# A change to a kernel

A Trainium2 kernel in Tile. Each change is traced through the code before it is run; then its result is given, and at the end why.

## The inputs

From the reference program:

~~~python
kernel_name = 'mk_adaln_d1_jaxref_r4_f4c4b8'
_drawn_inputs = setup_inputs
def setup_inputs(seed: int=0):
    np.random.seed(seed)
    _w = jnp.asarray
    def _L0_attn_setup():
        import jax, jax.numpy as jnp
        import numpy as np
        B, N, D_IN, D_OUT, H = (2, 512, 256, 256, 16)
        HEAD_DIM = D_OUT // H
        key = jax.random.key(seed)
        ks = jax.random.split(key, 8)
        s = 0.02
        return {'x': jax.random.normal(ks[0], (B, N, D_IN), dtype=jnp.float32), 'Wq': jax.random.normal(ks[1], (D_IN, D_OUT), dtype=jnp.float32) * s, 'Wk': jax.random.normal(ks[2], (D_IN, D_OUT), dtype=jnp.float32) * s, 'Wv': jax.random.normal(ks[3], (D_IN, D_OUT), dtype=jnp.float32) * s, 'Wo': jax.random.normal(ks[4], (D_OUT, D_OUT), dtype=jnp.float32) * s, 'bo': jnp.zeros((D_OUT,), dtype=jnp.float32), 'w': jax.random.uniform(ks[5], (H,), dtype=jnp.float32), 'v': jax.random.uniform(ks[6], (H,), dtype=jnp.float32)}
    _L0_attn_in = _L0_attn_setup()
    def _L0_ffn_setup():
        import jax, jax.numpy as jnp
        import numpy as np
        B, S, D = (4, 1024, 256)
        DD = 4 * D
        N_EXPERTS = 8
        CAPACITY = 1.0
        LN_EPS = 1e-05
        key = jax.random.key(seed)
        ks = jax.random.split(key, 8)
        s1 = 1.0 / np.sqrt(D)
        s2 = 1.0 / np.sqrt(DD)
        return {'x': jax.random.normal(ks[0], (B, S, D), jnp.float32), 'gate_w': jax.random.normal(ks[1], (N_EXPERTS, D), jnp.float32) * 0.02, 'ln_w': jnp.ones((D,), jnp.float32), 'ln_b': jnp.zeros((D,), jnp.float32), 'fc1s': jax.random.normal(ks[2], (N_EXPERTS, DD, D), jnp.float32) * s1, 'b1s': jax.random.normal(ks[3], (N_EXPERTS, DD), jnp.float32) * s1, 'fc2s': jax.random.normal(ks[4], (N_EXPERTS, D, DD), jnp.float32) * s2, 'b2s': jax.random.normal(ks[5], (N_EXPERTS, D), jnp.float32) * s2}
    _L0_ffn_in = _L0_ffn_setup()
    _L0_c = _w((lambda *s: np.random.randn(*s).astype(np.float32) * 0.05)(2, 256))
    _L0_wmod = _w((lambda *s: np.random.randn(*s).astype(np.float32) * 0.05)(256, 6 * 256) * 256 ** (-0.5))
    _d = {'L0_attn_x': _L0_attn_in['x'], 'L0_attn_Wq': _L0_attn_in['Wq'], 'L0_attn_Wk': _L0_attn_in['Wk'], 'L0_attn_Wv': _L0_attn_in['Wv'], 'L0_attn_Wo': _L0_attn_in['Wo'], 'L0_attn_bo': _L0_attn_in['bo'], 'L0_attn_w': _L0_attn_in['w'], 'L0_attn_v': _L0_attn_in['v'], 'L0_ffn_gate_w': _L0_ffn_in['gate_w'], 'L0_ffn_ln_w': _L0_ffn_in['ln_w'], 'L0_ffn_ln_b': _L0_ffn_in['ln_b'], 'L0_ffn_fc1s': _L0_ffn_in['fc1s'], 'L0_ffn_b1s': _L0_ffn_in['b1s'], 'L0_ffn_fc2s': _L0_ffn_in['fc2s'], 'L0_ffn_b2s': _L0_ffn_in['b2s'], 'L0_c': _L0_c, 'L0_wmod': _L0_wmod}
    _x0 = _d['L0_attn_x']
    _d['L0_attn_x'] = jax.random.normal(jax.random.fold_in(jax.random.key(seed), 1), (2, 2048, 256), dtype=_x0.dtype)
    del _x0
    return _d
def setup_inputs(seed=0):
    import zlib
    import numpy as np
    out = dict(_drawn_inputs(seed))
    spreads = {'L0_attn_bo': (0.0, 0.322), 'L0_ffn_ln_w': (1.0, 0.6), 'L0_ffn_ln_b': (0.0, 2.0)}
    factors = {'L0_attn_Wq': 8.0,
     'L0_attn_Wk': 8.0,
     'L0_attn_Wv': 8.0,
     'L0_attn_Wo': 8.0,
     'L0_attn_w': 8.0,
     'L0_attn_v': 8.0,
     'L0_ffn_b1s': 49.429,
     'L0_ffn_b2s': 64.0}
    for name, (base, spread) in spreads.items():
        noise = np.random.default_rng([zlib.crc32(name.encode()), seed]).standard_normal(out[name].shape)
        drawn = base * np.exp(spread * noise) if base else spread * noise
        out[name] = jnp.asarray(drawn.astype(out[name].dtype))
    for name, factor in factors.items():
        out[name] = (out[name] * factor).astype(out[name].dtype)
    return out
~~~

## The kernel

This version passes the check below. Parts that the changes do not touch are left out, as marked.

~~~python
from contextlib import ExitStack
import concourse.bass as bass
import concourse.tile as tile
from concourse import mybir
from concourse.bass import ds, ts
from concourse.masks import make_identity
from concourse._compat import with_exitstack
FP = mybir.dt.float32
BF = mybir.dt.bfloat16
HP = mybir.dt.float16
I32 = mybir.dt.int32
AF = mybir.ActivationFunctionType
# ... lines 13 to 16 left out
P = 128
B = 2
N = 2048
D = 256
H = 16
HD = D // H
RG = 4
HG = 2
VW = HD + 1
NQ = N // P
NT = B * NQ
NTOK = B * N
DC = D // P
E = 8
DF = 4 * D
FC = DF // P
CAP = NTOK // E
NS = CAP // P
# ... lines 35 to 38 left out
ZW = D + E
MASKED = -3.0e38
FAR = 1024.0
def bcast_rows(row: bass.AP, n: int) -> bass.AP:
    return row.rearrange("(o d) -> o d", o=1).broadcast_to([n, row.shape[0]])
def backwards(t: bass.AP, first: int, n: int) -> bass.AP:
    return bass.AP(tensor=t.tensor, offset=t.offset + first, ap=[list(t.ap[0]), [-1, n]])
def col(v: bass.AP) -> bass.AP:
# ... lines 47 to 52 stand in the diff
    def start(self):
        self.pe = self.dve = self.act = self.pool = 0.0
# ... lines 55 to 60 stand in the diff
        return self.next
    def two_banks(self) -> float:
        return sorted(self.free)[1]
    def mode(self, m: str):
        if m != self.now:
            self.pe += self.SWITCH
            self.now = m
    def scored(self, ns: list) -> float:
# ... lines 69 to 75 stand in the diff
        self.sc = self.dve - 30
# ... lines 77 to 101 stand in the diff
                self.free[self.next] = self.act + 100
        if dve:
# ... lines 104 to 109 stand in the diff
    tc: tile.TileContext,
    x: bass.AP,
    wq: bass.AP,
    wk: bass.AP,
    wv: bass.AP,
    wo: bass.AP,
    bo: bass.AP,
# ... lines 117 to 125 left out
    cT: bass.AP,
    wmod: bass.AP,
    out: bass.AP,
):
# ... lines 130 to 132 left out
    cst = ctx.enter_context(tc.tile_pool(name="cst", bufs=1))
    dram = ctx.enter_context(tc.tile_pool(name="dram", bufs=1, space=DRAM))
    rhat_d = dram.tile([H, RW], FP, name="rhat_d")
    z_d = dram.tile([NTOK, ZW], FP, name="z_d")
    q_d = [[dram.tile([P, 512], FP, name=f"q_d_{b}_{i}") for i in range(HG * 4)] for b in range(B)]
    k_d = [[dram.tile([P, 512], FP, name=f"k_d_{b}_{i}") for i in range(HG * 4)] for b in range(B)]
    v_d = [[dram.tile([512, 8 * VW], FP, name=f"v_d_{b}_{i}") for i in range(HG * 4)] for b in range(B)]
    ident = cst.tile([P, P], FP, name="ident")
    make_identity(nc, ident)
# ... lines 142 to 145 left out
    gw_sb = cst.tile([P, DC, E], FP, name="gw_sb")
    lnw_sb = cst.tile([P, DC], FP, name="lnw_sb")
    lnb_sb = cst.tile([P, DC], FP, name="lnb_sb")
    modr = cst.tile([P, B, 4, D], FP, name="modr")
    modc = cst.tile([P, 2, DC, B], FP, name="modc")
    gabo = cst.tile([P, B, D], FP, name="gabo")
    logits = cst.tile([P, NT, E], FP, name="logits")
    actx = ctx.enter_context(ExitStack())
    aw = actx.enter_context(tc.tile_pool(name="aw", bufs=1))
    xin = actx.enter_context(tc.tile_pool(name="xin", bufs=2))
    stat = actx.enter_context(tc.tile_pool(name="stat", bufs=2))
    hTp = actx.enter_context(tc.tile_pool(name="hTp", bufs=1))
    ev_p = actx.enter_context(tc.tile_pool(name="ev_p", bufs=3))
    krp = actx.enter_context(tc.tile_pool(name="krp", bufs=2))
# ... lines 160 to 170 stand in the diff
    ps_sc = actx.enter_context(tc.tile_pool(name="ps_sc", bufs=1, space=PSUM))
    ps_tr = actx.enter_context(tc.tile_pool(name="ps_tr", bufs=1, space=PSUM))
    ps_av = actx.enter_context(tc.tile_pool(name="ps_av", bufs=1, space=PSUM))
    plan = Plan()
    def turned(shape: list, name: str):
        return ps_tr.tile(shape, FP, name=name, tag=f"tr{plan.bank()}")
    def rstd_of(dst: bass.AP, var: bass.AP, name: str):
        v = stat.tile(list(dst.shape), FP, name=f"rv_{name}", tag="rv")
        t = stat.tile(list(dst.shape), FP, name=f"rt_{name}", tag="rt")
        r = stat.tile(list(dst.shape), FP, name=f"rr_{name}", tag="rr")
        nc.gpsimd.tensor_scalar(v, var, EPS, None, ALU.add)
        nc.gpsimd.tensor_tensor(r, v, mhalf.broadcast_to(list(dst.shape)), ALU.pow)
        nc.gpsimd.tensor_tensor(t, r, r, ALU.mult)
        nc.gpsimd.tensor_tensor(t, t, v, ALU.mult)
        nc.gpsimd.tensor_scalar(t, t, -0.5, 1.5, ALU.mult, ALU.add)
        nc.gpsimd.tensor_tensor(dst, r, t, ALU.mult)
    def shift_of(rs: bass.AP, mean: bass.AP, name: str):
        nb = stat.tile(list(rs.shape), FP, name=f"nb_{name}", tag=f"nb{name[0]}")
        nc.gpsimd.tensor_tensor(nb, mean, rs, ALU.mult)
        nc.gpsimd.tensor_scalar(nb, nb, -1.0, None, ALU.mult)
        return nb
    wq_sb = aw.tile([P, DC, D], FP, name="wq_sb")
    wk_sb = aw.tile([P, DC, D], FP, name="wk_sb")
    wv_sb = aw.tile([P, DC, D], FP, name="wv_sb")
    wo_sb = aw.tile([P, B, HG, D], FP, name="wo_sb")
    cs = aw.tile([P, DC, B], FP, name="cs")
    wm = []
    def modulation(load_more):
        warm = stat.tile([P, 1], FP, name="warm")
# ... lines 200 to 216 left out
        for i, (w, w_sb) in enumerate(((wq, wq_sb), (wk, wk_sb), (wv, wv_sb))):
# ... lines 218 to 225 left out
        nc.scalar.activation(sg, ct, AF.Exp, scale=-1.0)
# ... lines 227 to 235 left out
        row = aw.tile([P, 1], I32, name="row")
        nc.gpsimd.iota(row, pattern=[[0, 1]], base=0, channel_multiplier=1)
        nc.vector.tensor_scalar(row, row, P // H - 1, None, ALU.bitwise_and)
        first = aw.tile([P, 1], FP, name="first")
# ... lines 240 to 248 left out
        nc.scalar.activation(rd, dist, AF.Exp, bias=vw[:, 0:1], scale=negw)
# ... lines 250 to 256 left out
        nc.sync.dma_start(
            out=bass.AP(
                tensor=r.tensor, offset=r.offset + P - 1, ap=[[RW, H], [RC, P // H], [1, RC]]
# ... lines 260 to 262 left out
        pc = turned([P, 2 * DC, B], "pc")
        for m in range(2 * DC):
            for k in range(DC):
                nc.tensor.matmul(
                    pc[:, m, :], lhsT=wm[0][:, k, ts(m, P)], rhs=cs[:, k, :],
                    start=(k == 0), stop=(k == DC - 1),
                )
        nc.vector.tensor_copy(modc[:, 0, :, :], pc[:, 0:DC, :])
        nc.vector.tensor_scalar(modc[:, 1, :, :], pc[:, DC : 2 * DC, :], 1.0, None, ALU.add)
    def late_loads():
        for i in (1, 2):
            nc.sync.dma_start(
                out=wm[i], in_=wmod[:, ts(i, 512)].rearrange("(c p) f -> p c f", p=P)
            )
        for h in range(H):
            nc.sync.dma_start(out=wo_sb[ts(h % 8, HD), 1, h // 8, :], in_=wo[ds(32 * h, HD), :])
        nc.sync.dma_start(out=gw_sb, in_=gate_wT.rearrange("(c p) e -> p c e", p=P))
        nc.sync.dma_start(out=lnw_sb, in_=ln_w.rearrange("(c p) -> p c", p=P))
        nc.sync.dma_start(out=lnb_sb, in_=ln_b.rearrange("(c p) -> p c", p=P))
        for b in range(B):
            nc.sync.dma_start(out=gabo[:, b, :], in_=bcast_rows(bo, P))
    def gates(b: int):
        s = {}
        def spread():
# ... lines 287 to 301 stand in the diff
            nc.vector.tensor_scalar(sgn, g, 0.0, 2.0, ALU.is_ge, ALU.mult)
# ... lines 303 to 316 stand in the diff
        def load():
            s["x"] = xin.tile([P, 4, D], FP, name=f"xt_{u}", tag="xt")
# ... lines 319 to 348 stand in the diff
                nc.tensor.transpose(tr[:, k, :], s["x"][:, k, ts(f, P)], ident)
            nc.scalar.activation(
# ... lines 351 to 390 stand in the diff
            nc.sync.dma_start(
                out=inputs[b, h][0][ds(32 * r, HD), ts(c, 512)],
                in_=k_d[b][h // 8 * 4 + c][ts(h % 8, HD), :],
            )
    def values(b: int, h: int, c: int):
        nc.sync.dma_start(
            out=inputs[b, h][2][:, ts(c, 16 * VW)].rearrange("p (k f) -> p k f", f=4 * VW),
            in_=v_d[b][h // 8 * 4 + c][:, ts(h // 4 % 2, 4 * VW)].rearrange(
# ... lines 399 to 401 left out
    def head_inputs(b: int, h: int, chunks=range(4)):
        kr = krp.tile([P, N], FP, name=f"kr_{b}_{h}", tag="kr")
        tb = tabp.tile([P, N], FP, name=f"tb_{b}_{h}", tag="tab")
        row = rhat_d[h, :]
        nc.sync.dma_start(
            out=tb, in_=bass.AP(tensor=row.tensor, offset=row.offset, ap=[[1, P], [1, N]])
        )
        if h % 4 == 0:
            vg = vgp.tile([P, NQ * 4 * VW + HD], FP, name=f"vg_{b}_{h}", tag="vg")
            nc.gpsimd.memset(vg[:, NQ * 4 * VW :], 0.0)
# ... lines 412 to 418 left out
    def queries(at: int):
        if at >= B * H * 4:
            return
        b, h, c = at // (H * 4), at // 4 % H, at % 4
        qr = qrp.tile([P, 512], FP, name=f"qr_{b}_{h}_{c}", tag="qr")
        for r in range(RG):
            nc.sync.dma_start(
                out=qr[ds(32 * r, HD), :], in_=q_d[b][h // 8 * 4 + c][ts(h % 8, HD), :]
            )
        qrs[b, h, c] = qr
    def epilogue(b: int, g: int, cx, last: bool):
        u = f"{b}_{g}"
        s = {}
        _, sb, cb1, gb = (modr[:, b, i, :] for i in range(4))
        tt = nc.vector.tensor_tensor if last else nc.gpsimd.tensor_tensor
        def load():
            s["x1"] = ep.tile([P, 4, D], FP, name=f"x1_{u}", tag="x1")
            nc.sync.dma_start(
                out=s["x1"], in_=xr[ds(b * N + g * 512, 512), :].rearrange("(k p) d -> p k d", p=P)
            )
            for k in range(4):
                nc.gpsimd.tensor_tensor(s["x1"][:, k, :], s["x1"][:, k, :], gabo[:, b, :], ALU.add)
            s["mv2"] = stat.tile([P, 4, 2], FP, name=f"mv2_{u}", tag="mv2")
            s["mv3"] = stat.tile([P, 4, 2], FP, name=f"mv3_{u}", tag="mv3")
# ... lines 443 to 448 stand in the diff
                nc.tensor.transpose(tr[:, f, :], cx[:, 4 * g + k, ts(f, P)], ident)
# ... lines 450 to 472 stand in the diff
                h2, x1, AF.Identity, bias=s["nb2"][:, k : k + 1], scale=s["rs2"][:, k : k + 1]
            )
            plan.small(0, 380, 0)
            tt(h2, h2, cb1, ALU.mult)
            tt(h2, h2, sb, ALU.add)
            base = ep.tile([P, D], FP, name=f"base_{u}_{k}", tag="row", bufs=3)
# ... lines 479 to 495 stand in the diff
                nc.tensor.matmul(
                    pg, lhsT=s["hT2"][:, f, :], rhs=gw_sb[:, f, :],
# ... lines 498 to 507 stand in the diff
                z, s["h2"][:, k, :], AF.Identity, bias=s["nb3"][:, k : k + 1],
# ... lines 509 to 522 stand in the diff
    inputs = {}
    qrs = {}
    ctxs = {}
    groups = {}
    sums = {}
    queues = [[] for _ in range(RG)]
    order = []
    live = []
    turns = []
    closing = []
    dividing = []
    undivided = []
# ... lines 535 to 540 stand in the diff
        kr, tb, _ = inputs[b, h]
        qr = qrs[b, h, qs[0] // 4]
        sc = ps_sc.tile([P, RG, 512], FP, name=f"sc_{i}", tag="sc")
        s = sp.tile([P, N], FP, name=f"s_{i}", tag="s")
        m = stat.tile([P, 4], FP, name=f"m_{i}", tag="m", bufs=SB)
        at, spans = 0, []
        for q in qs:
            w = P * (q + 1) // RG
            for r in range(RG):
                nc.tensor.matmul(
                    sc[:, r, ds(at, w)],
                    lhsT=qr[ds(32 * r, HD), ts(q % 4, P)],
                    rhs=kr[ds(32 * r, HD), ts(r, w)],
                    start=True, stop=True,
                )
            spans.append((q, at, w))
            at += w
        for j, (q, at, w) in enumerate(spans):
            n = RG * w
            rev = bass.AP(
                tensor=tb.tensor, offset=tb.offset + n - 1, ap=[list(tb.ap[0]), [-w, RG], [-1, w]]
            )
            nc.vector.tensor_tensor_reduce(
                out=s[:, ds(RG * at, n)].rearrange("p (r w) -> p r w", w=w),
                in0=sc[:, :, ds(at, w)], in1=rev, scale=1.0, scalar=0.0,
                op0=ALU.mult, op1=ALU.max, accum_out=m[:, j : j + 1],
            )
        for j, (q, at, w) in enumerate(spans):
            n = RG * w
# ... lines 570 to 580 left out
        turns.append(dict(i=i, s=s, blocks=blocks, at=0, ready=ready))
        live_of = turns[-1]
        live_of["left"] = len(blocks)
    def turn(kn: int):
        u = turns[0]
        b, h, qs = units[u["i"]]
        k0 = u["at"]
        kn = min(kn, len(u["blocks"]) - k0)
        if k0 == 0:
            u["pt"] = ptp.tile([P, 16, P], FP, name=f"pt_{u['i']}", tag="pt")
            live.append(u)
        banks = plan.turned(kn)
        trs = [
            ps_tr.tile([P, 8, TR], FP, name=f"tr_{u['i']}_{k0}_{a}", tag=f"tr{banks[a]}")
            for a in range(TH)
        ]
        for k in range(kn):
            for a in range(TH):
                nc.tensor.transpose(
                    trs[a][:, k, :], u["s"][ts(a, TR), ts(k0 + k, P)], ident[ts(a, TR), ts(a, TR)]
                )
        for a in range(TH):
            nc.scalar.activation(
                u["pt"][:, ds(k0, kn), ts(a, TR)], trs[a][:, :kn, :], AF.Exp
            )
        for k in range(k0, k0 + kn):
            q, kt = u["blocks"][k]
            g = q // 4
            if (b, h, g) not in groups:
                grp = dict(left=sum(4 * g + j + 1 for j in range(4)), id=(b, h, g))
                grp["slot"] = len(groups) % RG
                groups[b, h, g] = grp
                order.append(grp)
            j = q % 4 if h % 2 == 0 else 3 - q % 4
            queues[j].append((groups[b, h, g], q, kt, u, k, plan.act))
        u["at"] += kn
        if u["at"] == len(u["blocks"]):
            turns.pop(0)
# ... lines 619 to 622 left out
    def products(n: int, part: bool):
        plan.mode("av")
        for _ in range(n):
            ok = heads_of(plan.pe)
            if not ok or (len(ok) < RG and not part):
                break
            full = False
            for j in ok:
                grp, q, kt, u, k, _ = queues[j].pop(0)
                b, h, g = grp["id"]
                nc.tensor.matmul(
                    avb[ds(32 * j, 32), grp["slot"], :],
                    lhsT=inputs[b, h][2][:, ds((4 * kt + h % 4) * VW, 32)], rhs=u["pt"][:, k, :],
# ... lines 636 to 640 left out
                grp["left"] -= 1
                if grp["left"] == 0:
                    order.remove(grp)
                    full = True
                    grp["sb"] = avp.tile([P, P], FP, name=f"avs_{b}_{h}_{g}", tag="avs", bufs=3)
                    closing.append(grp)
            plan.product()
            if full:
                nc.scalar.copy(closing[-1]["sb"], avb[:, closing[-1]["slot"], :])
                closing[-1]["ready"] = plan.gathered()
                break
# ... lines 652 to 658 stand in the diff
            while len(undivided) == CSB or len(undivided) == CSB - 1 and not may_divide():
# ... lines 660 to 666 stand in the diff
        plan.small(150, 220, 0)
        sums[b, h][1] += 1
        if h == H - 1:
            dividing.append((b, h, [g]))
        elif sums[b, h][1] == 4:
            dividing.append((b, h, list(range(4))))
    def may_divide():
        return bool(dividing) and (dividing[0][0] == 0 or read[0] == NQ)
    def divide():
        b, h, gs = dividing.pop(0)
        if gs[-1] == 3:
            undivided.remove((b, h))
        if h == 0:
            ctxs[b] = cxp.tile([P, NQ, D], FP, name=f"ctx_{b}", tag="ctx")
        cs = sums[b, h][0]
        rc = avp.tile([P, NQ], FP, name=f"rc_{b}_{h}_{gs[0]}", tag="rc")
        g0, gn = gs[0], len(gs)
        nc.vector.reciprocal(
            rc[:, 0 : 4 * gn].rearrange("p (q o) -> p q o", o=1),
            cs[:, ds(4 * g0, 4 * gn), HD:VW],
        )
        o = ctxs[b][:, ds(4 * g0, 4 * gn), ts(h, HD)].rearrange("p (g j) f -> p g j f", j=4)
        if h % 2:
            o = bass.AP(
                tensor=o.tensor, offset=o.offset + 3 * D,
                ap=[list(o.ap[0]), list(o.ap[1]), [-D, 4], list(o.ap[3])],
            )
        nc.vector.tensor_tensor(
            o, cs[:, ds(4 * g0, 4 * gn), 0:HD].rearrange("p (g j) f -> p g j f", j=4),
            rc[:, 0 : 4 * gn].rearrange("p (g j o) -> p g j o", j=4, o=1)
            .broadcast_to([P, gn, 4, HD]),
            ALU.mult,
        )
# ... lines 700 to 705 stand in the diff
            t = plan.pe
            s_at = None
            if i < len(units) and (not turns or turns[0]["i"] > i - SB):
                s_at = plan.sc
                if i < len(PACKS):
                    s_at = max(s_at, there[units[i][2][-1] // 4])
            t_at = None
# ... lines 713 to 719 stand in the diff
                av_at = max([plan.av] + [x[5] for x in heads]) if len(heads) == RG else max(
                    plan.av, min(x[5] for x in heads)
                )
            c_at = closing[0]["ready"] if closing else None
            ats = [a for a in (s_at, t_at, av_at, c_at) if a is not None]
            if not ats:
# ... lines 726 to 735 stand in the diff
                for w in behind.pop(i, []):
                    w()
                if qs[0] % 4 == 0:
                    queries((b * H + h) * 4 + qs[0] // 4 + 2)
                if qs == [4, 5]:
                    nh = b * H + h + 1
                    if nh < B * H:
                        head_inputs(*divmod(nh, H))
# ... lines 744 to 755 stand in the diff
            ):
                kn = 8
                if room < 8 * 54 + 100:
                    kn = max(4, int((room - 100) / 54))
                turn(kn)
            elif av_at is not None and av_at <= t:
                products(max(1, min(4, int((room - 95) / 218))), part)
            elif c_at is not None and c_at <= t:
# ... lines 764 to 792 stand in the diff
        chunk(1)
        behind = {0: [lambda: chunk(2)], 1: [lambda: chunk(3), after_chunks]}
        attention()
    actx.close()
    rt = ctx.enter_context(tc.tile_pool(name="rt", bufs=1))
    small = ctx.enter_context(tc.tile_pool(name="small", bufs=2))
    wp = ctx.enter_context(tc.tile_pool(name="wp", bufs=2))
    fp = ctx.enter_context(tc.tile_pool(name="fp", bufs=2))
    ps_r = ctx.enter_context(tc.tile_pool(name="ps_r", bufs=2, space=PSUM))
    ps_t = ctx.enter_context(tc.tile_pool(name="ps_t", bufs=2, space=PSUM))
    ps_h = ctx.enter_context(tc.tile_pool(name="ps_h", bufs=2, space=PSUM))
    ps_o = ctx.enter_context(tc.tile_pool(name="ps_o", bufs=2, space=PSUM))
    def weights(e: int):
        w1 = wp.tile([P, DC, DF], FP, name=f"w1_{e}", tag="w1")
        nc.sync.dma_start(out=w1, in_=fc1T[e].rearrange("(c p) f -> p c f", p=P))
        w2 = wp.tile([P, FC, D], FP, name=f"w2_{e}", tag="w2")
        nc.sync.dma_start(out=w2, in_=fc2T[e].rearrange("(c p) d -> p c d", p=P))
        b2b = wp.tile([P, D], FP, name=f"b2b_{e}", tag="b2b")
# ... lines 811 to 816 left out
    score = rt.tile([P, NT, E], FP, name="score")
    nc.vector.tensor_tensor(
        score, logits, red.rearrange("p (t o) -> p t o", o=1).broadcast_to([P, NT, E]), ALU.subtract
    )
    nc.scalar.activation(score, score, AF.Exp)
# ... lines 822 to 852 left out
    SEG = 2 * E
# ... lines 854 to 887 left out
    run = rt.tile([P, SEG, NT], FP, name="run")
# ... lines 889 to 892 left out
    above = rt.tile([P, E, 1], FP, name="above")
# ... lines 894 to 903 left out
    slot = rt.tile([P, E, NT], FP, name="slot")
# ... lines 905 to 939 left out
    def expert(e: int, picked, w1, w2, b2b):
        idx, second, zs = picked
        yT = fp.tile([P, DC, CAP], FP, name=f"yT_{e}", tag="yT")
        for f in range(DC):
            tr = ps_t.tile([P, NS, P], FP, name=f"trf_{e}_{f}", tag="t")
# ... lines 945 to 950 left out
        hT = fp.tile([P, FC, CAP], FP, name=f"hT_{e}", tag="hT")
# ... lines 952 to 961 left out
        for s in range(NS):
# ... lines 963 to 966 left out
            gate = fp.tile([P, D], FP, name=f"gate_{e}_{s}", tag="gate")
# ... lines 968 to 971 left out
            po = ps_o.tile([P, D], FP, name=f"pof_{e}_{s}", tag="o")
            for f in range(FC):
                nc.tensor.matmul(
                    po, lhsT=hT[:, f, ts(s, P)], rhs=w2[:, f, :],
# ... lines 976 to 990 left out
    for e in range(E):
        now, w_now = picked, loaded
# ... lines 993 to 1000 left out
def kernel(**inputs):
# ... lines 1002 to 1026 left out
    for name, a in laid.items():
        a = np.ascontiguousarray(a)
        arrays[f"in_{name}_dram"] = a
        args.append(
            nc.dram_tensor(f"in_{name}_dram", a.shape, mybir.dt.from_np(a.dtype), kind="ExternalInput").ap()
        )
    args.append(nc.dram_tensor("out_0_dram", (B, N, D), FP, kind="ExternalOutput").ap())
# ... lines 1034 to 1037 left out
~~~

## The check

Each version is built for the chip and then run in the instruction-level simulator with its race detector on. The run must end, and the outputs must be finite and agree with the reference within bounds. A version can fail by a data race, a semaphore race, a deadlock, NaN or inf, wrong values, a read of memory that it has not written, or a refusal by the build. The simulator fills memory that was never written with NaN and refuses most reads of bytes that still belong to an earlier tile. Tile gives a tile its slot at its first write; tiles of one tag take their slots in the order in which the code first writes them, while other ready work may be reordered; a deadlock over slots is found when the kernel is built.

## Change 1, to the kernel above

~~~diff
--- before.py
+++ after.py
@@ -47,6 +47,8 @@
     return v.rearrange("(h o) -> h o", o=1)
 class Plan:
     SWITCH = 95
+    WINDOW = 3413
+    BUSY = 0.7
     def __init__(self):
         self.next = 0
         self.start()
@@ -55,6 +57,7 @@
         self.sc = self.av = 0.0
         self.free = [0.0, 0.0, 0.0]
         self.now = ""
+        self.log = []
     def bank(self) -> int:
         self.next = min(range(3), key=lambda i: self.free[i])
         self.free[self.next] = max(self.pe, self.free[self.next]) + 1
@@ -69,7 +72,7 @@
         self.mode("s")
         self.pe = max(self.pe, self.sc)
         for n in ns:
-            self.pe += max(0.417 * P * n, 4 * 54) + 30
+            self.run(max(0.417 * P * n, 4 * 54) + 30)
         self.dve = max(self.dve, self.pe + 130)
         for n in ns:
             self.dve += P * n / 0.96 + 190
@@ -77,25 +80,27 @@
         for n in ns:
             self.dve += P * n / 1.92 + 185
         self.pool = max(self.pool, self.dve) + 350 * len(ns)
-        return self.dve + 250
+        return self.dve + 150
     def turned(self, kn: int) -> list:
         self.mode("t")
         banks = sorted(range(3), key=lambda i: self.free[i])[:TH]
-        self.pe += 54 * kn + 50
+        self.run(54 * kn + 50)
         for a in banks:
             self.act = max(self.act + 10, self.pe + 130) + 61 * kn + 10
             self.free[a] = self.act + 150
         return banks
     def product(self):
-        self.pe = max(self.pe, self.av) + 218
+        self.pe = max(self.pe, self.av)
+        self.run(218)
     def gathered(self) -> float:
         self.act = max(self.act, self.pe + 150) + 250
         self.av = self.act + 100
         return self.av
-    def small(self, pe: float, act: float, dve: float):
+    def small(self, pe: float, act: float, dve: float) -> float:
         if pe:
-            self.mode("t")
-            self.pe += pe
+            self.mode("f")
+            self.pe = max(self.pe, self.free[self.next] - 1)
+            self.run(pe)
         if act:
             self.act = max(self.act, self.pe + 130) + act
             if pe:
@@ -104,6 +109,26 @@
             self.dve = max(self.dve, self.pe + 130) + dve if pe and not act else self.dve + dve
             if pe and not act:
                 self.free[self.next] = self.dve + 100
+        return (self.dve if dve else self.act if act else self.pe) + 150
+    def pooled(self, ns: float, start: float = 0.0) -> float:
+        self.pool = max(self.pool, start, self.dve if not start else 0.0) + ns
+        return self.pool + 150
+    def bank_free(self) -> float:
+        return min(self.free)
+    def run(self, ns: float):
+        self.log.append((self.pe, self.pe + ns))
+        self.pe += ns
+        while self.log and self.log[0][1] < self.pe - 2 * self.WINDOW:
+            self.log.pop(0)
+    def cold(self, gap: float) -> int:
+        end = self.pe + gap
+        busy = sum(max(0.0, b - max(a, end - self.WINDOW)) for a, b in self.log)
+        if self.bank_free() > self.pe + 50:
+            return 0
+        return int(min(self.BUSY * self.WINDOW - busy, gap - 150) / 109)
+    def warmed(self, n: int):
+        self.free[self.next] = self.pe + 1
+        self.run(109 * n)
 @with_exitstack
 def adaln_block_kernel(
     ctx: ExitStack,
@@ -160,11 +185,11 @@
     qrp = actx.enter_context(tc.tile_pool(name="qrp", bufs=3))
     vgp = actx.enter_context(tc.tile_pool(name="vgp", bufs=2))
     tabp = actx.enter_context(tc.tile_pool(name="tabp", bufs=2))
-    SB = 4
+    SB = 3
     sp = actx.enter_context(tc.tile_pool(name="sp", bufs=SB))
     PTB = 5
     ptp = actx.enter_context(tc.tile_pool(name="ptp", bufs=PTB))
-    CSB = 5
+    CSB = 9
     avp = actx.enter_context(tc.tile_pool(name="avp", bufs=2))
     cxp = actx.enter_context(tc.tile_pool(name="cxp", bufs=1))
     ep = actx.enter_context(tc.tile_pool(name="ep", bufs=2))
@@ -287,15 +312,16 @@
             s["c"] = ep.tile([P, DC, P], FP, name=f"csr_{b}", tag="cT")
             for k in range(DC):
                 nc.gpsimd.tensor_scalar(s["c"][:, k, :], ones_f, cs[:, k, b : b + 1], None, ALU.mult)
-        def half(i: int):
-            pr = turned([P, 512], f"pr_{b}_{i}")
+            return plan.pooled(1500)
+        def part(i: int):
+            pr = turned([P, P], f"pr_{b}_{i}")
             for k in range(DC):
                 nc.tensor.matmul(
-                    pr, lhsT=s["c"][:, k, :], rhs=wm[1 + i][:, k, :],
+                    pr, lhsT=s["c"][:, k, :], rhs=wm[1 + i // 4][:, k, ts(i % 4, P)],
                     start=(k == 0), stop=(k == DC - 1),
                 )
-            nc.scalar.copy(modr[:, b, 2 * i : 2 * i + 2, :].rearrange("p s d -> p (s d)"), pr)
-            plan.small(1750, 600, 0)
+            nc.scalar.copy(modr[:, b, i // 2, ts(i % 2, P)], pr)
+            return plan.small(427, 220, 0)
         def away(i: int):
             g = modr[:, b, i, :]
             sgn = ep.tile([P, D], FP, name=f"sgn_{b}_{i}", tag="row", bufs=3)
@@ -303,14 +329,18 @@
             nc.vector.scalar_tensor_tensor(g, g, -1.0, g, ALU.mult, ALU.max)
             nc.vector.tensor_scalar(g, g, 0.25, None, ALU.max)
             nc.vector.scalar_tensor_tensor(g, sgn, 1.0, g, ALU.subtract, ALU.mult)
-            plan.small(0, 0, 1600)
+            return plan.small(0, 0, 1600)
         def rest():
             nc.gpsimd.tensor_scalar(modr[:, b, 2, :], modr[:, b, 2, :], 1.0, None, ALU.add)
             ga = modr[:, b, 0, :]
             nc.gpsimd.tensor_tensor(gabo[:, b, :], gabo[:, b, :], ga, ALU.mult)
             for g in range(HG):
                 nc.gpsimd.tensor_tensor(wo_sb[:, b, g, :], wo_sb[:, 1, g, :], ga, ALU.mult)
-        return [spread, lambda: half(0), lambda: half(1), lambda: away(0), lambda: away(3), rest]
+            return plan.pooled(4000)
+        work = [("pool", 0, spread)]
+        work += [("pe", 427, lambda i=i: part(i)) for i in range(8)]
+        work += [("dve", 1600, lambda: away(0)), ("dve", 1600, lambda: away(3)), ("pool", 0, rest)]
+        return work
     def prologue(b: int, c: int, hT, first: bool):
         u = f"{b}_{c}"
         s = {}
@@ -319,30 +349,31 @@
             nc.sync.dma_start(
                 out=s["x"], in_=xr[ds(b * N + c * 512, 512), :].rearrange("(k p) d -> p k d", p=P)
             )
-        def stats():
             s["mv"] = stat.tile([P, 4, 2], FP, name=f"mv1_{u}", tag="mv1")
             s["rs"] = stat.tile([P, 4], FP, name=f"rs1_{u}", tag="rs1")
-            for k in range(4):
-                st = stat.tile([P, 6], FP, name=f"st1_{u}_{k}", tag="st")
-                nc.vector.bn_stats(st, s["x"][:, k, :])
-                nc.vector.bn_aggr(s["mv"][:, k, :], st)
+            return plan.pe + 6000
+        def stats(k: int):
+            st = stat.tile([P, 6], FP, name=f"st1_{u}_{k}", tag="st")
+            nc.vector.bn_stats(st, s["x"][:, k, :])
+            nc.vector.bn_aggr(s["mv"][:, k, :], st)
+            return plan.small(0, 0, 600)
+        def spread():
             rstd_of(s["rs"], s["mv"][:, :, 1], f"1_{u}")
             if not first:
                 s["nb"] = shift_of(s["rs"], s["mv"][:, :, 0], f"1_{u}")
-            plan.small(0, 0, 2400)
-        def apply():
-            for k in range(4):
-                x = s["x"][:, k, :]
-                if first:
-                    nc.vector.tensor_scalar(
-                        x, x, s["mv"][:, k, 0:1], s["rs"][:, k : k + 1], ALU.subtract, ALU.mult
-                    )
-                else:
-                    nc.scalar.activation(
-                        x, x, AF.Identity, bias=s["nb"][:, k : k + 1], scale=s["rs"][:, k : k + 1]
-                    )
-            plan.small(0, 0 if first else 1600, 1600 if first else 0)
             s["hT"] = hT if hT is not None else hTp.tile([P, DC, 512], FP, name=f"hT_{u}", tag="hT")
+            return plan.pooled(3500)
+        def apply(k: int):
+            x = s["x"][:, k, :]
+            if first:
+                nc.vector.tensor_scalar(
+                    x, x, s["mv"][:, k, 0:1], s["rs"][:, k : k + 1], ALU.subtract, ALU.mult
+                )
+                return plan.small(0, 0, 320)
+            nc.scalar.activation(
+                x, x, AF.Identity, bias=s["nb"][:, k : k + 1], scale=s["rs"][:, k : k + 1]
+            )
+            return plan.small(0, 380, 0)
         def turn(f: int):
             tr = turned([P, 4, P], f"tr1_{u}_{f}")
             for k in range(4):
@@ -351,40 +382,56 @@
                 s["hT"][:, f, :], tr.rearrange("p c t -> p (c t)"), AF.Identity,
                 bias=modc[:, 0, f, b : b + 1], scale=modc[:, 1, f, b : b + 1],
             )
-            plan.small(500, 600, 0)
-        def qk(g: int, w_sb, dst, tag: str):
-            pp = turned([P, 512], f"p{tag}_{u}_{g}")
+            return plan.small(436, 600, 0)
+        def qk(g: int, w_sb, dst, tag: str, parts: list):
+            n = len(parts) * P
+            pp = turned([P, n], f"p{tag}_{u}_{g}_{parts[0]}")
             for k in range(DC):
                 nc.tensor.matmul(
-                    pp, lhsT=w_sb[:, k, ts(g, P)], rhs=s["hT"][:, k, :],
+                    pp, lhsT=w_sb[:, k, ts(g, P)], rhs=s["hT"][:, k, ds(parts[0] * P, n)],
                     start=(k == 0), stop=(k == DC - 1),
                 )
-            t = ev_p.tile([P, 512], FP, name=f"{tag}_{u}_{g}", tag="qk")
-            nc.scalar.copy(t, pp)
-            nc.sync.dma_start(out=dst[b][g * 4 + c], in_=t)
-            plan.small(1750, 600, 0)
-        def val(g: int):
-            pv = turned([P, 4, P], f"pv_{u}_{g}")
-            for i in range(4):
+            if parts[0] == 0:
+                s[tag, g] = ev_p.tile([P, 512], FP, name=f"{tag}_{u}_{g}", tag="qk")
+            nc.scalar.copy(s[tag, g][:, ds(parts[0] * P, n)], pp)
+            if parts[-1] == 3:
+                nc.sync.dma_start(out=dst[b][g * 4 + c], in_=s[tag, g])
+            return plan.small(427 * len(parts), 120 + 120 * len(parts), 0)
+        def val(g: int, parts: list):
+            pv = turned([P, len(parts), P], f"pv_{u}_{g}_{parts[0]}")
+            for j, i in enumerate(parts):
                 for k in range(DC):
                     nc.tensor.matmul(
-                        pv[:, i, :], lhsT=s["hT"][:, k, ts(i, P)], rhs=wv_sb[:, k, ts(g, P)],
+                        pv[:, j, :], lhsT=s["hT"][:, k, ts(i, P)], rhs=wv_sb[:, k, ts(g, P)],
                         start=(k == 0), stop=(k == DC - 1),
                     )
-            vt = ev_p.tile([P, 4, 8, VW], FP, name=f"vt_{u}_{g}", tag="vt", bufs=2)
-            nc.gpsimd.memset(vt[:, :, :, HD:VW], 1.0)
-            nc.scalar.copy(vt[:, :, :, 0:HD], pv.rearrange("p k (h f) -> p k h f", f=HD))
-            nc.sync.dma_start(
-                out=v_d[b][g * 4 + c].rearrange("(k p) f -> p k f", p=P),
-                in_=vt.rearrange("p k h f -> p k (h f)"),
-            )
-            plan.small(1850, 600, 0)
-        work = [load, stats, apply]
-        work += [lambda f=f: turn(f) for f in range(DC)]
+            if parts[0] == 0:
+                vt = s["v", g] = ev_p.tile([P, 4, 8, VW], FP, name=f"vt_{u}_{g}", tag="vt", bufs=2)
+                nc.gpsimd.memset(vt[:, :, :, HD:VW], 1.0)
+            vt = s["v", g]
+            nc.scalar.copy(
+                vt[:, ds(parts[0], len(parts)), :, 0:HD],
+                pv.rearrange("p k (h f) -> p k h f", f=HD),
+            )
+            if parts[-1] == 3:
+                nc.sync.dma_start(
+                    out=v_d[b][g * 4 + c].rearrange("(k p) f -> p k f", p=P),
+                    in_=vt.rearrange("p k h f -> p k (h f)"),
+                )
+            return plan.small(427 * len(parts), 120 + 120 * len(parts), 0)
+        work = [("dma", 0, load)]
+        work += [("dve", 600, lambda k=k: stats(k)) for k in range(4)]
+        work += [("pool", 0, spread)]
+        work += [("dve" if first else "act", 380, lambda k=k: apply(k)) for k in range(4)]
+        work += [("pe", 436, lambda f=f: turn(f)) for f in range(DC)]
         for g in range(HG):
-            work.append(lambda g=g: qk(g, wk_sb, k_d, "k"))
-            work.append(lambda g=g: qk(g, wq_sb, q_d, "q"))
-            work.append(lambda g=g: val(g))
+            cuts = [[0, 1, 2, 3]] if first and g == 0 else [[i] for i in range(4)]
+            for one in (
+                lambda p, g=g: qk(g, wk_sb, k_d, "k", p),
+                lambda p, g=g: qk(g, wq_sb, q_d, "q", p),
+                lambda p, g=g: val(g, p),
+            ):
+                work += [("pe", 427 * len(p), lambda p=p, one=one: one(p)) for p in cuts]
         return work
     def keys(b: int, h: int, c: int):
         for r in range(RG):
@@ -443,6 +490,7 @@
             s["rs2"] = stat.tile([P, 4], FP, name=f"rs2_{u}", tag="rs2")
             s["rs3"] = stat.tile([P, 4], FP, name=f"rs3_{u}", tag="rs3")
             s["h2"] = ep.tile([P, 4, D], FP, name=f"h2_{u}", tag="h2", bufs=1)
+            return plan.pe
         def turn(k: int):
             tr = turned([P, HG, P], f"trc_{u}_{k}")
             for f in range(HG):
@@ -450,23 +498,36 @@
             s["cT"] = ep.tile([P, HG, P], FP, name=f"cT_{u}_{k}", tag="cT")
             nc.scalar.copy(s["cT"], tr)
             read[b] += 1
-            plan.small(280, 380, 0)
-        def project(k: int):
-            po = turned([P, D], f"po_{u}_{k}")
+            return plan.small(218, 380, 0)
+        def project(k: int, half: int):
+            n = D if last else P
+            po = turned([P, n], f"po_{u}_{k}_{half}")
             for f in range(HG):
                 nc.tensor.matmul(
-                    po, lhsT=s["cT"][:, f, :], rhs=wo_sb[:, b, f, :],
+                    po, lhsT=s["cT"][:, f, :], rhs=wo_sb[:, b, f, ds(half * P, n)],
                     start=(f == 0), stop=(f == HG - 1),
                 )
             x1 = s["x1"][:, k, :]
-            nc.vector.tensor_tensor(x1, po, x1, ALU.add)
+            if last:
+                nc.vector.tensor_tensor(x1, po, x1, ALU.add)
+                return plan.small(853, 0, 350)
+            if half == 0:
+                s["po"] = ep.tile([P, D], FP, name=f"pos_{u}_{k}", tag="row", bufs=3)
+            nc.scalar.copy(s["po"][:, ts(half, P)], po)
+            t = plan.small(427, 220, 0)
+            if half:
+                nc.gpsimd.tensor_tensor(x1, s["po"], x1, ALU.add)
+                return plan.pooled(900, t)
+            return t
+        def stats(k: int):
             st = stat.tile([P, 6], FP, name=f"st2_{u}_{k}", tag="st")
-            nc.vector.bn_stats(st, x1)
+            nc.vector.bn_stats(st, s["x1"][:, k, :])
             nc.vector.bn_aggr(s["mv2"][:, k, :], st)
-            if k == 3:
-                rstd_of(s["rs2"], s["mv2"][:, :, 1], f"2_{u}")
-                s["nb2"] = shift_of(s["rs2"], s["mv2"][:, :, 0], f"2_{u}")
-            plan.small(950, 0, 1050)
+            return plan.small(0, 0, 600)
+        def spread():
+            rstd_of(s["rs2"], s["mv2"][:, :, 1], f"2_{u}")
+            s["nb2"] = shift_of(s["rs2"], s["mv2"][:, :, 0], f"2_{u}")
+            return plan.pooled(3500)
         def modulate(k: int):
             x1, h2 = s["x1"][:, k, :], s["h2"][:, k, :]
             nc.scalar.activation(
@@ -479,17 +540,20 @@
             nc.gpsimd.tensor_tensor(base, h2, gb, ALU.mult)
             nc.gpsimd.tensor_tensor(base, base, x1, ALU.add)
             nc.sync.dma_start(out=outr[ds(b * N + (4 * g + k) * P, P), :], in_=base)
+            return plan.pooled(3200, plan.act)
+        def spread2(k: int):
+            st = stat.tile([P, 6], FP, name=f"st3_{u}_{k}", tag="st")
+            nc.vector.bn_stats(st, s["h2"][:, k, :])
+            nc.vector.bn_aggr(s["mv3"][:, k, :], st)
+            return plan.small(0, 0, 600)
         def score(k: int):
             h2 = s["h2"][:, k, :]
-            st = stat.tile([P, 6], FP, name=f"st3_{u}_{k}", tag="st")
-            nc.vector.bn_stats(st, h2)
-            nc.vector.bn_aggr(s["mv3"][:, k, :], st)
             tr = turned([P, DC, P], f"trg_{u}_{k}")
             for f in range(DC):
                 nc.tensor.transpose(tr[:, f, :], h2[:, ts(f, P)], ident)
             s["hT2"] = ep.tile([P, DC, P], FP, name=f"hT2_{u}_{k}", tag="cT")
             nc.scalar.copy(s["hT2"], tr)
-            plan.small(280, 380, 600)
+            return plan.small(218, 380, 0)
         def gate(k: int):
             pg = turned([P, E], f"pg_{u}_{k}")
             for f in range(DC):
@@ -498,10 +562,12 @@
                     start=(f == 0), stop=(f == DC - 1),
                 )
             nc.scalar.copy(logits[:, b * NQ + 4 * g + k, :], pg)
-            plan.small(450, 250, 0)
+            t = plan.small(200, 250, 0)
             if k == 3:
                 rstd_of(s["rs3"], s["mv3"][:, :, 1], f"3_{u}")
                 s["nb3"] = shift_of(s["rs3"], s["mv3"][:, :, 0], f"3_{u}")
+                return plan.pooled(3500)
+            return t
         def rows(k: int):
             z = ep.tile([P, D], FP, name=f"z_{u}_{k}", tag="row", bufs=3)
             nc.scalar.activation(
@@ -509,14 +575,21 @@
                 scale=s["rs3"][:, k : k + 1],
             )
             nc.sync.dma_start(out=z_d[ds(b * N + (4 * g + k) * P, P), 0:D], in_=z)
-            plan.small(0, 380, 0)
-        work = [load]
+            return plan.small(0, 380, 0)
+        work = [("dma", 0, load)]
         for k in range(4):
-            work += [lambda k=k: turn(k), lambda k=k: project(k)]
-        work += [lambda k=k: modulate(k) for k in range(4)]
+            work.append(("pe", 218, lambda k=k: turn(k)))
+            work += [
+                ("pe", 853 if last else 427, lambda k=k, i=i: project(k, i))
+                for i in range(1 if last else 2)
+            ]
+            work.append(("dve", 600, lambda k=k: stats(k)))
+        work += [("pool", 0, spread)]
+        work += [("act", 380, lambda k=k: modulate(k)) for k in range(4)]
         for k in range(4):
-            work += [lambda k=k: score(k), lambda k=k: gate(k)]
-        work += [lambda k=k: rows(k) for k in range(4)]
+            work.append(("dve", 600, lambda k=k: spread2(k)))
+            work += [("pe", 218, lambda k=k: score(k)), ("pe", 200, lambda k=k: gate(k))]
+        work += [("act", 380, lambda k=k: rows(k)) for k in range(4)]
         return work
     PACKS = [[0, 1, 2, 3], [4, 5], [6, 7]] + [[q] for q in range(8, NQ)]
     units = [(b, h, qs) for b in range(B) for h in range(H) for qs in PACKS]
@@ -535,6 +608,9 @@
     there = {}
     read = [0] * B
     fillers = []
+    past = [0.0]
+    due = [0, 1, 1e9]
+    serial = iter(range(1 << 20))
     avb = ps_av.tile([P, RG, P], FP, name="avb")
     def scores(i: int):
         b, h, qs = units[i]
@@ -652,7 +728,7 @@
     def close_group():
         grp = closing.pop(0)
         b, h, g = grp["id"]
-        plan.mode("t")
+        plan.mode("f")
         tr = turned([P, RG, 32], f"trs_{b}_{h}_{g}")
         nc.tensor.transpose(tr.rearrange("p j f -> p (j f)"), grp["sb"], ident)
         if (b, h) not in sums:
@@ -660,7 +736,7 @@
                 if dividing and may_divide():
                     divide()
                 else:
-                    fillers.pop(0)()
+                    filler()
             sums[b, h] = [avp.tile([P, NQ, VW], FP, name=f"cs_{b}_{h}", tag="cs", bufs=CSB), 0]
             undivided.append((b, h))
         nc.scalar.copy(sums[b, h][0][:, ts(g, 4), :], tr[:, :, 0:VW])
@@ -700,6 +776,29 @@
         plan.small(0, 0, 200 + 150 * gn)
         if h == H - 1:
             fillers.extend(epilogue(b, gs[0], ctxs[b], b == B - 1))
+            more(max(turns[-1]["i"] if turns else 0, H * len(PACKS)), 8 * len(PACKS))
+    def filler():
+        kind, cost, fn = fillers.pop(0)
+        past[0] = fn() or 0.0
+    def fill(kinds, gap: float):
+        if not fillers or fillers[0][0] not in kinds:
+            return False
+        kind, cost, _ = fillers[0]
+        at = dict(pe=plan.pe, dve=plan.dve, act=plan.act, pool=plan.pool).get(kind, plan.pe)
+        if past[0] > max(at, plan.pe) or (kind == "pe" and plan.bank_free() > plan.pe + 100):
+            return False
+        if kind == "pe" and cost + (0 if plan.now == "f" else 95) > gap:
+            return False
+        filler()
+        return True
+    def warm(gap: float):
+        n = plan.cold(gap)
+        if n > 0:
+            tr = turned([P, 4, P], f"warm_{next(serial)}")
+            plan.mode("f")
+            for k in range(n):
+                nc.tensor.transpose(tr[:, k % 4, :], ident, ident)
+            plan.warmed(n)
     def attention():
         i = 0
         while i < len(units) or turns or any(queues) or closing or dividing or fillers:
@@ -713,7 +812,6 @@
             if turns and (turns[0]["at"] or len(live) < PTB):
                 t_at = max(turns[0]["ready"], plan.two_banks())
             part = i >= len(units) or len(live) >= PTB
-            n_av = min((len(q) for q in queues), default=0)
             av_at = None
             heads = [q[0] for q in queues if q and q[0][0] in order[:2]]
             if len(heads) == RG or (part and heads):
@@ -726,10 +824,17 @@
                 if may_divide():
                     divide()
                 elif fillers:
-                    fillers.pop(0)()
+                    filler()
                 continue
+            room = s_at - t if s_at is not None else 1e9
             if min(ats) > t:
-                plan.pe = t = min(ats)
+                gap = min(ats) - t
+                if fill(("pe",), room if late(i) else gap + 120):
+                    continue
+                if i > len(PACKS):
+                    warm(gap)
+                plan.pe = t = max(plan.pe, min(ats))
+                room = s_at - t if s_at is not None else 1e9
             if s_at is not None and s_at <= t + 60:
                 scores(i)
                 b, h, qs = units[i]
@@ -744,12 +849,15 @@
                 i += 1
                 if may_divide():
                     divide()
-                for _ in range(3 if b and read[0] < NQ else 1):
-                    if fillers:
-                        fillers.pop(0)()
+                n = 0
+                while n < 2 and fill(("dve", "act", "pool", "dma"), 0):
+                    n += 1
                 continue
-            room = (s_at - t if s_at is not None else 1e9)
-            if c_at is not None and c_at <= t and plan.now == "t":
+            if fill(("act", "pool", "dma"), 0):
+                continue
+            if late(i) and fill(("pe",), room - 50):
+                continue
+            if c_at is not None and c_at <= t and plan.now in ("t", "f"):
                 close_group()
             elif t_at is not None and t_at <= t and (
                 plan.act - t < 700 or av_at is None or av_at > t
@@ -764,29 +872,35 @@
                 close_group()
             else:
                 raise AssertionError("nothing to do")
+    def late(i: int):
+        i0, i1, n = due
+        return len(fillers) > n * max(0.0, i1 - i) / (i1 - i0)
+    def more(i: int, units_for: int):
+        due[:] = i, i + units_for, len(fillers)
     ENG = mybir.EngineType
     with tc.manual_schedule(engines={ENG.PE, ENG.DVE, ENG.Activation, ENG.Pool}):
         hT0 = cxp.tile([P, 4, DC, 512], FP, name="hT0", tag="ctx")
         ahead = [prologue(0, c, hT0[:, c, :, :], True) for c in range(4)]
         def chunk(c: int):
-            for w in ahead[c][1:8]:
+            for _, _, w in ahead[c][1:15]:
                 w()
             if c + 2 < 4:
-                ahead[c + 2][0]()
+                ahead[c + 2][0][2]()
             keys(0, 0, c)
             values(0, 0, c)
             if c < 2:
                 queries(c)
             there[c] = plan.act + 5000
-            fillers.extend(ahead[c][8:])
+            fillers.extend(ahead[c][15:])
         def after_chunks():
             late_loads()
             for b in range(B):
                 fillers.extend(gates(b))
             for c in range(4):
                 fillers.extend(prologue(1, c, None, False))
-        ahead[0][0]()
-        modulation(ahead[1][0])
+            more(1, H * len(PACKS) - 16)
+        ahead[0][0][2]()
+        modulation(ahead[1][0][2])
         head_inputs(0, 0, [])
         plan.start()
         chunk(0)
~~~

### Trace

1. Hunks in order.
- `Plan`: adds a busy log, `run`, `pooled`, `cold`, `warmed`; `small` now returns a time and waits for the modelled bank. Model only.
- `SB` 4→3 (tags "s", "m"), `CSB` 5→9 (tag "cs").
- `gates`: `half` becomes eight `part` pieces of [P,128]; work items become (kind, cost, fn).
- `prologue`: `stats`, `apply`, `qk`, `val` are cut up; "qk", "vt" tiles live across pieces; `spread` makes "hT".
- `epilogue`: `project` halves through a "row" tile; stats split off.
- `close_group` calls `filler()`; new `fill`, `warm`, `late`, `more`.
- `attention`: one unconditional filler per unit is replaced by fills by gap or lateness.
- Driver: slices `[1:15]`, `[15:]`; `more(1, H * len(PACKS) - 16)`.

2. Space. "s" loses one [P,N] tile, 8192 bytes per partition. "cs" gains four [P,16,17] fp32 tiles, 4 × 1088 = 4352 bytes. "m" shrinks. The shown pool changes free space.

3. Slice indices. For `first`, the work is load 0, stats 1–4, spread 5, apply 6–9, turn 10–11, then g=0 uncut: 12, 13, 14. Thus `[1:15]` ends after g=0, and `[15:]` is g=1: 3 × 4 = 12 pieces. Four chunks leave 48 fillers. Indices agree.

4. Are the pieces of one tile complete? In `qk`, part 0 makes `s[tag, g]`, parts 0–3 write columns 0–511, and part 3 starts the DMA. In `val`, the memset covers all ones columns at part 0, and four copies cover the rest. In `project`, halves 0 and 1 fill `s["po"]` before the Pool add. GpSimd reads there `s["po"]` and `x1`, both SBUF, which suits the Trainium skill's PSUM page (GpSimd cannot access PSUM). All bytes have writers.

5. `warm`: transposes of `ident` into [P,4,128] fp32, 2048 bytes, one bank. Nobody reads it. The bank's previous reader is an ACT instruction written earlier, so the PE wait is satisfiable. This closes.

6. Who still reads `hT0`, and when must its slot pass on? `hT0 = cxp.tile(..., tag="ctx")` and `ctxs[b] = cxp.tile(..., tag="ctx")` share one slot: `cxp` has `bufs=1`. `ctx_0` is first written by `divide()` for (0, 0), on DVE. All 48 g=1 pieces read `hT0`: `rhs=s["hT"][:, k, ds(parts[0] * P, n)]` and `lhsT=s["hT"][:, k, ts(i, P)]`. Do they all precede that divide in the written order?

7. The gate does not check it: `may_divide` is true for `dividing[0][0] == 0`. The earlier version left 3 × 4 = 12 chunk fillers and popped one after every unit: 12 pops by unit index 11, and head 0 fills units 0–10 with some lag before its last group closes. That just fits. The new loop must place 48.

8. Run the model. After `plan.start()`, chunk 0 spends on PE 2 × 436 + 3 × 1708 = 5996; ACT ends near 6726, so `there[0]` is about 11726. Chunk 1 brings PE to about 11992 and `there[1]` to about 17722. At i=0, t = 11992 and s_at = 11726: `scores(0)` goes at once, no filler. PE is then near 13070; `behind` runs chunk 2, PE near 19150.

9. At i=1, `plan.sc` is about 15300 and `there[1]` is 17722, both below t, so `scores(1)` goes at once too. The tail call takes only `("dve", "act", "pool", "dma")`, while `fillers[0]` has kind "pe": none runs. Chunk 3 follows, PE near 26000. `after_chunks` adds gates 2 × 12 = 24 and prologues 4 × 36 = 144. So `due = [1, 161, 216]`, with all 48 chunk pieces still queued.

10. Forced pace: `late(i)` asks for `len(fillers) > 216 * (161 - i) / 160`. At i=3 the bound is 213.3, about 3 done; at i=13 it is 199.8, about 16 done. `late` forces no more than that.

11. Could idle PE time supply the remaining 32? At i=2, `plan.sc` is near 22200 and t is 26000, so scores again goes at once; DVE then ends near 30760. Units 3–10 hold 100 blocks: DVE takes 100 × 128 × (1/0.96 + 1/1.92) = 20000, plus 8 × 375 = 3000, ending near 54000. PE starts near 26900 and needs about 5600 for scores, 6000–7000 for transposes, 6000–7000 for products (218 per four blocks), plus 95 per mode switch: about 22000 in all. Idle is roughly 5000, at 427 or more per piece about 11 pieces, and the pace of step 10 draws on the same time. A fill outside lateness needs a gap of at least 402 after a switch. The estimate is 16 to 25 pieces by i=13, against 48.

12. When does `divide` for (0, 0) come? Head 0's last unit is i=10. A unit can be scored only while `turns[0]["i"] > i - SB`, so unit 13 requires unit 10 transposed or not more than two behind; its products and the close of group 3 follow within a unit or two. Since `if may_divide(): divide()` stands after every `scores`, the call falls near i=12–14. `CSB` 9 does not delay it: that loop only adds early divides.

13. Follow it. Under `manual_schedule` PE, DVE, ACT and Pool keep the written order. DVE reaches the multiply into `ctx_0` and waits for `hT0`'s release. The release needs the remaining g=1 matmuls on PE. Those stand behind later `scores`, which need "sc" (`bufs=1`) freed by `tensor_tensor_reduce` instructions behind that multiply on DVE. The cycle closes: DVE waits for PE, PE for DVE. DVE keeps the written order under `manual_schedule`, so nothing passes the blocked multiply.

14. Other places. "qk" (3) and "vt" (2) may hold a part-filled tile while a chunk takes others; at steps 8–9 no piece had run, so this does not arise. Pacing for `head_inputs(1, 0)` at i=166 lies after the due point 161. In `close_group`, a filler in the loop might pick the bank of the pending `tr`; the larger `CSB` makes entry rare.

15. Weighing. The strongest finding is steps 6–13: 48 readers of `hT0` paced across 160 units, while its only slot is claimed after about 13. The counts rest on the model's own numbers with a wide margin, 16–25 against 48. A cycle over slots is found at build, before any value is computed. The forecast is a deadlock.

Verdict before the run: it deadlocks (chance of passing: 9 in 100).

### Result

The version deadlocked.

~~~text
DeadlockException: Deadlock detected!
Tile xt_1_2_8456 (needed by I-8457, InstDMACopy from kernel.py::349) is waiting for a slot of tag 'xt' of pool 'xin' (bufs=2); all of that tag's slots are held by xt_1_0_4759, xt_1_1_6538.
Tile x1_0_0_13213 (needed by I-13214, InstDMACopy from kernel.py::483) is waiting for a slot of tag 'x1' of pool 'ep' (bufs=2); all of that tag's slots are held by wm_1_198, wm_2_199.
Tile tb_0_3_2176 (needed by I-2177, InstDMACopy from kernel.py::453) is waiting for a slot of tag 'tab' of pool 'tabp' (bufs=2); all of that tag's slots are held by tb_0_1_638, tb_0_2_1366.
Tile kr_0_3_2175 (needed by I-2178, InstDMACopy from kernel.py::438) is waiting for a slot of tag 'kr' of pool 'krp' (bufs=2); all of that tag's slots are held by kr_0_1_637, kr_0_2_1365.
Tile qr_0_2_2_2087 (needed by I-2088, InstDMACopy from kernel.py::472) is waiting for a slot of tag 'qr' of pool 'qrp' (bufs=3); all of that tag's slots are held by qr_0_1_3_1360, qr_0_2_0_1527, qr_0_2_1_1789.
Tile ctx_0_1794 (needed by I-1797, InstTensorTensor from kernel.py::770) is waiting for a slot of tag 'ctx' of pool 'cxp' (bufs=1); all of that tag's slots are held by hT0_185.
Tile sc_20_1919 (needed by I-1922, InstMatmult from kernel.py::626) is waiting for a slot of tag 'sc' of pool 'ps_sc' (bufs=1); all of that tag's slots are held by sc_19_1845.
If the tiles on a line above must be live at the same time, raise bufs= for their tag or give some of them another tag.
  line 1148, in kernel: with tile.TileContext(nc) as tc:
~~~

## Trying a fix

Steps 6 to 13 found this: ctx_0_1794 waits for tag 'ctx' (bufs=1), held by hT0_185; sc_20_1919 waits behind sc_19_1845. Queued pieces must precede their consumer in written order, here and before `head_inputs(1, 0)`, whose k_d and v_d writers are only paced.

~~~diff
--- before.py
+++ after.py
@@ -610,4 +610,5 @@
     fillers = []
     past = [0.0]
+    of_hT0 = []
     due = [0, 1, 1e9]
     serial = iter(range(1 << 20))
@@ -729,7 +730,4 @@
         grp = closing.pop(0)
         b, h, g = grp["id"]
-        plan.mode("f")
-        tr = turned([P, RG, 32], f"trs_{b}_{h}_{g}")
-        nc.tensor.transpose(tr.rearrange("p j f -> p (j f)"), grp["sb"], ident)
         if (b, h) not in sums:
             while len(undivided) == CSB or len(undivided) == CSB - 1 and not may_divide():
@@ -740,4 +738,7 @@
             sums[b, h] = [avp.tile([P, NQ, VW], FP, name=f"cs_{b}_{h}", tag="cs", bufs=CSB), 0]
             undivided.append((b, h))
+        plan.mode("f")
+        tr = turned([P, RG, 32], f"trs_{b}_{h}_{g}")
+        nc.tensor.transpose(tr.rearrange("p j f -> p (j f)"), grp["sb"], ident)
         nc.scalar.copy(sums[b, h][0][:, ts(g, 4), :], tr[:, :, 0:VW])
         plan.small(150, 220, 0)
@@ -754,4 +755,6 @@
             undivided.remove((b, h))
         if h == 0:
+            while fillers and fillers[0] in of_hT0:
+                filler()
             ctxs[b] = cxp.tile([P, NQ, D], FP, name=f"ctx_{b}", tag="ctx")
         cs = sums[b, h][0]
@@ -846,4 +849,6 @@
                     nh = b * H + h + 1
                     if nh < B * H:
+                        while nh == H and fillers:
+                            filler()
                         head_inputs(*divmod(nh, H))
                 i += 1
@@ -892,4 +897,5 @@
                 queries(c)
             there[c] = plan.act + 5000
+            of_hT0.extend(ahead[c][15:])
             fillers.extend(ahead[c][15:])
         def after_chunks():
~~~

The 48 pieces lead the FIFO `fillers`, so the first divide now follows every g=1 reader of `hT0`. Draining before unit 166's `head_inputs` likewise writes batch 1's inputs first. `close_group` opens `tr` only after its loop, so no drained piece can claim a bank whose reader is still unwritten. No tile is added. A second slot cycle or a fault in left-out lines remains possible, but each drained piece writes its consumer directly, which makes a pass likely. Chance of passing: 82 in 100.

The patched version passed the check.

The pass confirms that the patched order breaks the slot cycle; it was not run on a chip. The patch cures the fault but gives up gap filling for pieces still queued at either drain; `may_divide` could wait instead. Neither the `head_inputs` drain nor the moved `tr` was tested alone, so neither is proven. "each drained piece writes its consumer directly" is false: the readers of `load`'s tile are in later pieces.

## Why change 1 failed

A slot passes on only after all accesses to its earlier tile: the rule is Tile's, and the message shows `ctx_0` waiting for the slot that `hT0` still holds. Nothing in `may_divide` asked whether the readers of `hT0` were written. Before the change the loop protected these lines, popping one filler per unit over 12 pieces, so the readers stood ahead of the claim.

On a chip. The build stops while the instructions are being ordered, so no program exists and nothing reaches a chip.

The trace in hindsight. The forecast was right, by the real cause; steps 6, 7 and 13 decided it.

Step 12 is false: "the call falls near i=12–14". `qr_0_2_1_1789` belongs to unit 18 (head 1, q=12), and `ctx_0_1794` comes after it, so the call follows the scores of unit 18. Unit 13 could be scored only with unit 10 transposed, so "within a unit or two" is false as well. The "after about 13" of step 15 repeats the error. Step 15's "paced across 160 units" is true of all 216 pieces, not of the 48: these lead the queue, and `late` asks for the last of them near i=36, still well after unit 18. "That loop only adds early divides" is false too, since the loop's other branch runs `filler()`.

Step 8 is false: PE "5996" leaves out `SWITCH`; 95 + 5996 = 6091, so `there[0]` is 11821, and the branch at i=0 is unchanged. By the same count `there[1]` is 17817, not the 17722 of steps 8 and 9, and the branch at i=1 is unchanged too. Step 1's "one unconditional filler per unit" is not true of every unit: the removed loop popped up to three when `b and read[0] < NQ`. Step 5's "an ACT instruction" is too narrow: with `last`, `project` has its bank read by DVE, and an earlier `warm` tile has no reader; the access waited for is still one written earlier.

Step 11's "16 to 25" is an estimate; the message shows only that some `hT0` readers were still unwritten ahead of unit 20's scores.

Step 14 rests `head_inputs(1, 0)` on the due point 161, but `late` only permits a fill and does not force one: `fill` can still refuse. Step 10's "Forced pace" has the same fault. Its last doubt, a filler taking the bank of the pending `tr`, was not shown by a run. The patched version drains before the first and makes `tr` after the loop for the second.

To carry over. When a change lets queued work slip later in the written order, find for each tile that this work accesses the later tile that claims its slot. The claim waits for all of those accesses, so none of them may stand behind work that itself waits for the claim. Writing the last of them before the claim is a simple way to ensure this.
